# A change to a kernel

A Trainium2 kernel in Tile for eight cores. Each change is traced through the code before it is run; then its result is given, and at the end why.

## The inputs

From the reference program:

~~~python
kernel_name = 'mk_decoder_postln_d1_seqx_r8_ae8476'
~~~

The reference program's inputs, by name, type and shape, before any split over the cores:

~~~text
x: bfloat16 [16, 56, 128]
ctx_1024: bfloat16 [16, 1500, 128]
mask_1x1xSxS2_ff0: bfloat16 [1, 1, 56, 1500]
L0_attn_Wq: bfloat16 [128, 128]
L0_attn_bq: bfloat16 [128]
L0_attn_Wk: bfloat16 [128, 128]
L0_attn_bk: bfloat16 [128]
L0_attn_Wv: bfloat16 [128, 128]
L0_attn_bv: bfloat16 [128]
L0_attn_Wo: bfloat16 [128, 128]
L0_attn_bo: bfloat16 [128]
L0_attn_slopes: bfloat16 [16]
L0_xattn_Wq: bfloat16 [128, 128]
L0_xattn_bq: bfloat16 [128]
L0_xattn_Wk: bfloat16 [128, 128]
L0_xattn_bk: bfloat16 [128]
L0_xattn_Wv: bfloat16 [128, 128]
L0_xattn_bv: bfloat16 [128]
L0_xattn_Wo: bfloat16 [128, 128]
L0_xattn_bo: bfloat16 [128]
L0_ffn_shared_w1: bfloat16 [512, 128]
L0_ffn_shared_b1: bfloat16 [512]
L0_ffn_shared_w2: bfloat16 [128, 512]
L0_ffn_shared_b2: bfloat16 [128]
L0_ffn_router_w: bfloat16 [8, 128]
L0_ffn_router_b: bfloat16 [8]
L0_ffn_spec_w1: bfloat16 [8, 512, 128]
L0_ffn_spec_b1: bfloat16 [8, 512]
L0_ffn_spec_w2: bfloat16 [8, 128, 512]
L0_ffn_spec_b2: bfloat16 [8, 128]
~~~

## The kernel

This version passes the check below. Parts that the changes do not touch are left out, as marked.

~~~python
import math
import ml_dtypes
import numpy as np
import concourse.bass as bass
import concourse.tile as tile
from concourse import mybir
BF = mybir.dt.bfloat16
F32 = mybir.dt.float32
AF = mybir.ActivationFunctionType
ALU = mybir.AluOpType
AX = mybir.AxisListType
NB = 2
Q = 56
TOK = NB * Q
D = 128
KT = 12
KP = 125
SK = 1500
NE = 8
FF = 512
# ... lines 21 to 24 left out
def input_shard_spec():
    return {
        "x": (CORES, None, None),
        "ctx_1024": (CORES, None, None),
        "L0_ffn_spec_w1": (CORES, None, None),
        "L0_ffn_spec_w2": (CORES, None, None),
    }
def _tables():
    p = np.arange(128)
    own = ((p[:, None] % 64) // 8 == np.arange(8)[None, :]).astype(np.float32)
    kpos = np.zeros((128, 64), np.float32)
    lim = np.zeros((128, 2), np.float32)
    for base in (0, 64):
        kpos[base, :Q] = np.arange(Q) - (Q - 1)
        kpos[base + 1, :Q] = np.arange(Q)
        lim[base, 1] = 3e38
        lim[base + 1, 0] = -3e38
    m4 = ((p[:, None] % 32) // 8 == np.arange(4)[None, :]).astype(np.float32)
# ... lines 43 to 48 stand in the diff
    ins = {k: v[tuple(slice(None) for _ in v.shape)] for k, v in ins.items()}
    out = outs[0][:, :, :]
    bt_np = _tables()
    bt_d = nc.inline_tensor(bt_np, name="bt_tab")
    NBT = bt_np.shape[1]
    with (
        tc.sbuf_pool(name="cst", bufs=1) as cst,
        tc.sbuf_pool(name="wrk", bufs=1) as wrk,
        tc.sbuf_pool(name="prob", bufs=3) as prob,
        tc.manual_schedule(),
    ):
        psA_cm = tc.psum_pool(name="psA", bufs=1)
        psA = psA_cm.__enter__()
        def bank(slot, name, dtype=F32):
            return psA.tile([128, 512] if dtype == F32 else [128, 1024], dtype, name=name, tag=f"a{slot}", bufs=1)
        bt = cst.tile([128, NBT], BF, name="bt")
        x_sb = cst.tile([TOK, D], BF, name="x_sb")
        w1 = [cst.tile([128, D], BF, name=f"w1_{i}") for i in range(4)]
        w2 = [cst.tile([128, D], BF, name=f"w2_{i}") for i in range(4)]
        ctxT = [cst.tile([128, SK], BF, name=f"ctxT{b}") for b in range(NB)]
        ctxr = cst.tile([NB * REM, D], BF, name="ctxr")
        bcol = [cst.tile([128, 1], BF, name=f"bcol{i}") for i in range(6)]
        sl = cst.tile([128, 8], BF, name="sl")
        msk = cst.tile([2 * Q, SK // 2], BF, name="msk")
        mskt = cst.tile([128, 2 * KP], BF, name="mskt")
        rtw = cst.tile([NE, D], BF, name="rtw")
        shw1 = cst.tile([128, 4, D], BF, name="shw1")
        shw2 = cst.tile([128, FF], BF, name="shw2")
        spw1 = cst.tile([128, 4, D], BF, name="spw1")
        spw2 = cst.tile([128, FF], BF, name="spw2")
        zrow = cst.tile([128, 3, D], BF, name="zrow")
        b2m = cst.tile([128, D], BF, name="b2m")
        b1r = cst.tile([128, D], BF, name="b1r")
        ones = cst.tile([128, 32], BF, name="ones")
        one0 = cst.tile([128, TOK], BF, name="one0")
        epsc = cst.tile([128, 1], F32, name="epsc")
        mhalf = cst.tile([128, 1], F32, name="mhalf")
        xT = wrk.tile([128, NB, 64], BF, name="xT")
        v1 = wrk.tile([128, 16, NB, 9], BF, name="v1")
        combp = wrk.tile([128, 128], BF, name="combp")
        warmer = cst.tile([128, 512], BF, name="warmer")
        SP.dma_start(out=x_sb[:], in_=ins["x"].rearrange("b q d -> (b q) d"))
        ACT.dma_start(out=bt[:], in_=bt_d[:, :])
        SP.dma_start(out=w1[0][:], in_=ins["L0_attn_Wq"])
        ACT.dma_start(out=w1[1][:], in_=ins["L0_attn_Wk"])
        ACT.preload_act_table_set("natural_log_exp_and_others")
        SP.dma_start(out=w1[2][:], in_=ins["L0_attn_Wv"])
        SP.dma_start(out=w2[1][:], in_=ins["L0_xattn_Wk"])
        SP.dma_start_transpose(out=ctxT[0][:, :SK - REM], in_=ins["ctx_1024"][0, :SK - REM])
        ACT.dma_start(out=w1[3][:], in_=ins["L0_attn_Wo"])
        ACT.dma_start(out=w2[2][:], in_=ins["L0_xattn_Wv"])
        SP.dma_start(out=ctxr[:], in_=ins["ctx_1024"][:, SK - REM:])
        SP.dma_start(out=w2[0][:], in_=ins["L0_xattn_Wq"])
        for h in range(2):
            SP.dma_start(out=msk[Q * h:Q * h + Q], in_=ins["mask_1x1xSxS2_ff0"][0, 0, :, SK // 2 * h:SK // 2 * (h + 1)])
        SP.dma_start(out=spw1[:], in_=ins["L0_ffn_spec_w1"][0].rearrange("(c p) d -> p c d", c=4))
        SP.dma_start(out=spw2[:], in_=ins["L0_ffn_spec_w2"][0])
        SP.dma_start_transpose(out=ctxT[1][:, :SK - REM], in_=ins["ctx_1024"][1, :SK - REM])
        SP.dma_start(out=shw1[:], in_=ins["L0_ffn_shared_w1"].rearrange("(c p) d -> p c d", c=4))
        SP.dma_start(out=shw2[:], in_=ins["L0_ffn_shared_w2"])
        SP.dma_start(out=w2[3][:], in_=ins["L0_xattn_Wo"])
        for r in range(2):
            SP.dma_start(out=mskt[64 * r:64 * r + Q], in_=ins["mask_1x1xSxS2_ff0"][0, 0, :, SK - 2 * KP:])
        def bias_col(i, n):
            POOL.dma_start(out=bcol[i][:], in_=ins[n].unsqueeze(1))
        for r in range(2):
            POOL.dma_start(out=sl[64 * r:64 * r + 64, :],
                           in_=ins["L0_attn_slopes"][8 * r:8 * r + 8].unsqueeze(0).to_broadcast([64, 8]))
# ... lines 117 to 120 left out
        DVE.memset(zrow[:], 0.0)
        POOL.dma_start(out=zrow[0:1, 0], in_=ins["L0_attn_bo"].unsqueeze(0))
        slr = cst.tile([128, 8, Q], BF, name="slr")
        lim = bt[:, 200:202]
        POOL.tensor_scalar(out=slr[:], in0=sl[:].unsqueeze(2).to_broadcast([128, 8, Q]), scalar1=lim[:, 0:1],
# ... lines 126 to 129 left out
        DVE.memset(v1[:], 0.0)
        for b in range(NB):
            DVE.memset(v1[64 * b:64 * b + Q, :, b, 8:9], 1.0)
        DVE.memset(epsc[:], EPS)
        DVE.memset(one0[:], 0.0)
        DVE.memset(one0[0:1, :], 1.0)
        DVE.memset(b1r[:], 0.0)
        DVE.memset(b2m[:], 0.0)
        DVE.memset(combp[:], 0.0)
        DVE.memset(combp[:, 8:9], 1.0)
        DVE.memset(ones[:], 1.0)
        DVE.memset(mhalf[:], -0.5)
        DVE.memset(warmer[:], 0.0)
        POOL.dma_start(out=zrow[0:1, 1], in_=ins["L0_xattn_bo"].unsqueeze(0))
        POOL.dma_start(out=b2m[0:8], in_=ins["L0_ffn_spec_b2"])
        POOL.dma_start(out=b2m[8:9], in_=ins["L0_ffn_shared_b2"].unsqueeze(0))
        POOL.dma_start(out=zrow[0:1, 2, :NE], in_=ins["L0_ffn_router_b"].unsqueeze(0))
        POOL.dma_start(out=rtw[:], in_=ins["L0_ffn_router_w"])
        POOL.dma_start(out=b1r[0:4], in_=ins["L0_ffn_shared_b1"].rearrange("(c p) -> c p", c=4))
        POOL.dma_start(out=b1r[4:36], in_=ins["L0_ffn_spec_b1"].rearrange("e (c p) -> (e c) p", c=4))
        o = 0
        ident = bt[:, o:o + 128]; o += 128
        own8 = bt[:, o:o + 8]; o += 8
        kpos = bt[:, o:o + 64]; o += 64
        lim = bt[:, o:o + 2]; o += 2
        m4 = bt[:, o:o + 4]; o += 4
        eq = bt[:, o:o + Q]; o += Q
        def ln_stats(r, name):
            st = wrk.tile([TOK, 6], F32, name=name + "_st")
            mv = wrk.tile([TOK, 2], F32, name=name + "_mv")
            DVE.bn_stats(out=st[:], in_=r)
            DVE.bn_aggr(out=mv[:], in_=st[:])
            return mv
        def rstd_act(mv, name):
            rs = wrk.tile([TOK, 1], F32, name=name + "_rs")
            lv = wrk.tile([TOK, 1], F32, name=name + "_lv")
            ACT.activation(out=lv[:], in_=mv[:, 1:2], func=AF.Ln, bias=epsc[:TOK, 0:1])
            ACT.activation(out=rs[:], in_=lv[:], func=AF.Exp, scale=-0.5)
            return rs
        def rstd_pool(mv, name):
            rs = wrk.tile([TOK, 1], F32, name=name + "_rs")
            ve = wrk.tile([TOK, 1], F32, name=name + "_ve")
            DVE.tensor_scalar(out=ve[:], in0=mv[:, 1:2], scalar1=EPS, scalar2=None, op0=ALU.add)
            POOL.tensor_tensor(out=rs[:], in0=ve[:], in1=mhalf[:TOK], op=ALU.pow)
            return rs
        def normalise(mv, rs, r, o):
            DVE.tensor_scalar(out=o, in0=r, scalar1=mv[:, 0:1], scalar2=rs[:, 0:1], op0=ALU.subtract, op1=ALU.mult)
        def w_T(slot, w, name, evict):
            pt = bank(slot, name + "_p", BF)
# ... lines 179 to 186 left out
        def q_scale(qps, bias, name):
            qs = wrk.tile([128, TOK], BF, name=name + "_s")
            DVE.tensor_scalar(out=qs[:], in0=qps, scalar1=bias, scalar2=1.0 / math.sqrt(8.0), op0=ALU.add, op1=ALU.mult)
            return qs
        def q_block(qs, b, name):
            t = wrk.tile([128, 8, Q], BF, name=f"{name}_{b}")
            DVE.tensor_tensor(out=t[:], in0=qs[:, Q * b:Q * b + Q].unsqueeze(1).to_broadcast([128, 8, Q]),
                              in1=own[:], op=ALU.mult)
            return t
        def warm(slot, n, w=128):
            scratch = bank(slot, "scratch")
            for _ in range(n):
                PE.matmul(scratch[:, :w], ident, warmer[:, :w], start=True, stop=True)
        own = cst.tile([128, 8, Q], BF, name="own")
        k2 = [cst.tile([128, SK], BF, name=f"k2_{b}") for b in range(NB)]
        v2 = [cst.tile([KP, KT, D], BF, name=f"v2_{b}") for b in range(NB)]
        def keys(slot, b, h, evict):
            t = bank(slot, f"pk2_{b}{h}")
            PE.matmul(t[:, :500], wk2T, ctxT[b][:, 500 * h:500 * h + 500], start=True, stop=True)
            if evict == "act":
                ACT.activation(out=k2[b][:, 500 * h:500 * h + 500], in_=t[:, :500], func=AF.Identity, bias=bcol[3][:, 0:1])
            else:
                DVE.tensor_scalar(out=k2[b][:, 500 * h:500 * h + 500], in0=t[:, :500], scalar1=bcol[3][:, 0:1],
                                  scalar2=None, op0=ALU.add)
        def values_mm(b, h, t):
            for i in range(4):
                k = 4 * h + i
                PE.matmul(t[:KP, 128 * i:128 * i + 128], ctxT[b][:, KP * k:KP * k + KP], wv2T, start=True, stop=True)
        def values_out(b, h, t):
            DVE.tensor_copy(out=v2[b][:, 4 * h:4 * h + 4].rearrange("p t d -> p (t d)"), in_=t[:KP, :])
        px = bank(0, "px", BF)
        PE.transpose(px[:, :TOK], x_sb[:], ident[:TOK, :TOK])
        DVE.tensor_copy(out=xT[:, :, :Q], in_=px[:, :TOK].rearrange("p (b q) -> p b q", b=NB))
        wqT = w_T(1, w1[0], "wqT", by_dve)
        DVE.tensor_copy(out=own[:], in_=own8.unsqueeze(2).to_broadcast([128, 8, Q]))
        wkT = w_T(2, w1[1], "wkT", by_act)
        xTf = xT[:].rearrange("p b q -> p (b q)")
        pq = bank(4, "pq")
        PE.matmul(pq[:, :128], wqT, xTf, start=True, stop=True)
        pk = bank(5, "pk")
        PE.matmul(pk[:, :128], wkT, xTf, start=True, stop=True)
        kT = wrk.tile([128, NB, 64], BF, name="kT")
        qs1 = wrk.tile([128, NB, Q], BF, name="qs1")
        DVE.tensor_scalar(out=qs1[:], in0=pq[:, :128].rearrange("p (b q) -> p b q", b=NB)[:, :, :Q], scalar1=bcol[0][:, 0:1],
                          scalar2=1.0 / math.sqrt(8.0), op0=ALU.add, op1=ALU.mult)
        ACT.activation(out=kT[:].rearrange("p b q -> p (b q)"), in_=pk[:, :128], func=AF.Identity, bias=bcol[1][:, 0:1])
        qs1f = qs1[:].rearrange("p b q -> p (b q)")
        qb1 = [q_block(qs1f, b, "qb1") for b in range(NB)]
        wvT = w_T(3, w1[2], "wvT", by_act)
        s1 = [bank(6 + r, f"s1_{r}") for r in range(2)]
        def self_scores(b):
            for r in range(2):
                PE.matmul(s1[r][64 * b:64 * b + 64, :448], kT[64 * r:64 * r + 64, b],
                          qb1[b][64 * r:64 * r + 64].rearrange("p h q -> p (h q)"), start=True, stop=False)
        self_scores(0)
        pv = bank(0, "pv")
        PE.matmul(pv[:, :D], xTf, wvT, start=True, stop=True)
        self_scores(1)
        for r in range(2):
            for b in range(NB):
                PE.matmul(s1[r][64 * b:64 * b + 64, :448], kpos[64 * r:64 * r + 64, :],
                          slr[64 * r:64 * r + 64].rearrange("p h q -> p (h q)"), start=False, stop=True)
        for b in range(NB):
            DVE.tensor_copy(out=v1[64 * b:64 * b + Q, :, b, 0:8], in_=pv[64 * b:64 * b + Q, :D].rearrange("p (h d) -> p h d", d=8))
        p1 = wrk.tile([128, 2, 8, Q], BF, name="p1")
        for r in range(2):
            ACT.activation(out=p1[:, r].rearrange("p h q -> p (h q)"), in_=s1[r][:, :448], func=AF.Exp)
        wk2T = w_T(1, w2[1], "wk2T", by_dve)
        woT = w_T(2, w1[3], "woT", by_dve)
        prx = bank(3, "prx", BF)
        PE.transpose(prx[:, :NB * REM], ctxr[:], ident[:NB * REM, :NB * REM])
        for b in range(NB):
            DVE.tensor_copy(out=ctxT[b][:, SK - REM:], in_=prx[:, REM * b:REM * b + REM])
        wv2T = w_T(4, w2[2], "wv2T", by_dve)
        wq2T = w_T(0, w2[0], "wq2T", by_dve)
        pn = bank(5, "pn")
        for r in range(2):
            for h in range(8):
                e = 8 * r + h
                PE.matmul(pn[:Q, 18 * e:18 * e + 18], p1[:, r, h], v1[:, e].rearrange("p b n -> p (b n)"), start=True, stop=True)
        pn4 = pn[:Q, :288].rearrange("p (h b n) -> p h b n", h=16, b=NB)
        rd1 = wrk.tile([Q, 16, NB], F32, name="rd1")
        DVE.reciprocal(out=rd1[:], in_=pn4[:, :, :, 8])
        on1 = wrk.tile([Q, NB, 16, 8], BF, name="on1")
        DVE.tensor_tensor(out=on1[:].rearrange("p b h d -> p h b d"), in0=pn4[:, :, :, 0:8],
                          in1=rd1[:].unsqueeze(3).to_broadcast([Q, 16, NB, 8]), op=ALU.mult)
        keys(6, 0, 0, "act")
        keys(7, 0, 1, "act")
        pot = bank(2, "pot", BF)
        for b in range(NB):
            PE.transpose(pot[:, Q * b:Q * b + Q], on1[:, b].rearrange("p h d -> p (h d)"), ident[:Q, :Q])
        oT = wrk.tile([128, TOK], BF, name="oT")
        DVE.tensor_scalar(out=oT[:], in0=pot[:, :TOK], scalar1=bcol[2][:, 0:1], scalar2=None, op0=ALU.add)
        po1 = bank(3, "po1")
        PE.matmul(po1[:TOK, :D], ident[:TOK, :TOK], x_sb[:], start=True, stop=False)
        PE.matmul(po1[:TOK, :D], one0[:], zrow[:, 0], start=False, stop=False)
        keys(1, 0, 2, "act")
        PE.matmul(po1[:TOK, :D], oT[:], woT, start=False, stop=True)
        r1 = po1[:TOK, :D]
        mv1 = ln_stats(r1, "ln1")
        rs1 = rstd_act(mv1, "ln1")
        pm = bank(4, "pm", BF)
        for t in range(KT // 2):
            PE.transpose(pm[:KP, 128 * t:128 * t + 2 * Q], msk[:, KP * t:KP * t + KP], ident[:2 * Q, :2 * Q])
        em = cst.tile([KP, 2, KT // 2, Q], BF, name="em")
        ACT.activation(out=em[:].rearrange("p a t q -> p t a q"),
                       in_=pm[:KP, :768].rearrange("p (t c) -> p t c", t=KT // 2)[:, :, :2 * Q].rearrange("p t (a q) -> p t a q", a=2),
                       func=AF.Exp)
# ... lines 295 to 298 left out
        x1b = wrk.tile([TOK, D], BF, name="x1b")
        normalise(mv1, rs1, r1, x1b[:])
        px1 = bank(0, "px1", BF)
        PE.transpose(px1[:, :TOK], x1b[:], ident[:TOK, :TOK])
        x1T = wrk.tile([128, TOK], BF, name="x1T")
        DVE.tensor_copy(out=x1T[:], in_=px1[:, :TOK])
        keys(5, 1, 0, "act")
        pq2 = bank(1, "pq2")
        PE.matmul(pq2[:, :TOK], wq2T, x1T[:], start=True, stop=True)
        qs2 = q_scale(pq2[:, :TOK], bcol[4][:, 0:1], "qb2")
        qb2 = [q_block(qs2, 0, "qb2")]
        keys(0, 1, 1, "act")
        tv.append(bank(4, "pv2_2"))
        values_mm(0, 2, tv[2])
        warm(2, 3)
        values_out(0, 2, tv[2])
        x1 = wrk.tile([TOK, D], F32, name="x1")
        normalise(mv1, rs1, r1, x1[:])
# ... lines 317 to 322 stand in the diff
        NG = NB * 8
        probs, accs = {}, {}
        def scores(g):
            s2 = psX.tile([128, 3, 512], F32, name=f"s2_{g}", tag="sc", bufs=2)
            folded = g == NG - 1
            for k in range(3):
                u = 3 * g + k
                b, t, r = u // 24, (u % 24) // 2, u % 2
                if k == 0:
                    PE.matmul(s2[:, k, :256], ident, warmer[:, :256], start=True, stop=True)
                if folded:
                    PE.matmul(s2[:KP, k, :448], mskc[64 * r:64 * r + Q, KP * (t - KT + 2):KP * (t - KT + 2) + KP],
                              eqr[64 * r:64 * r + Q].rearrange("p h q -> p (h q)"), start=True, stop=False)
                PE.matmul(s2[:KP, k, :448], k2[b][64 * r:64 * r + 64, KP * t:KP * t + KP],
                          qb2[b][64 * r:64 * r + 64].rearrange("p h q -> p (h q)"), start=not folded, stop=True)
            p2 = prob.tile([KP, 3, 448], BF, name="p2", bufs=6)
            ACT.activation(out=p2[:], in_=s2[:KP, :, :448], func=AF.Exp)
            probs[g] = p2
        def masked(g):
# ... lines 342 to 344 left out
            p3 = prob.tile([KP, 3, 448], BF, name="p3", bufs=7)
            k = 0
            while k < 3:
# ... lines 348 to 350 left out
                DVE.tensor_tensor(out=p3[:, k:k + n].rearrange("p r (h q) -> p (r h) q", q=Q),
                                  in0=p2[:, k:k + n].rearrange("p r (h q) -> p (r h) q", q=Q),
                                  in1=em[:, t].unsqueeze(1).to_broadcast([KP, 8 * n, Q]), op=ALU.mult)
                k += n
            probs[g] = p3
        def pv_tile(b, t):
            if t == 0:
                accs[b] = psX.tile([128, 512], F32, name=f"a2_{b}", tag="sm", bufs=2)
            acc = accs[b]
            us = [24 * b + 2 * t + r for r in range(2)]
            ps = [probs[u // 3][:, u % 3] for u in us]
            for i in range(2):
                for g in range(4):
                    cs = slice((g % 2) * 224, (g % 2) * 224 + 224)
                    lhs = v2[b][:, t, 32 * g:32 * g + 32] if i == 0 else ones[:KP, :32]
                    PE.matmul(acc[32 * g:32 * g + 32, 224 * i:224 * i + 224], lhs, ps[g // 2][:, cs],
                              start=(t == 0 and i == 0), stop=(t == KT - 1), skip_group_check=True)
        own_w = cst.tile([128, 2 * FF], BF, name="own_w")
# ... lines 369 to 374 stand in the diff
        cc = cc_cm.__enter__()
        recv_w, recv_y = cc.sems
        late = {}
        def spare(name, dtype=F32):
            return psX.tile([128, 512] if dtype == F32 else [128, 1024], dtype, name=name, tag="sm", bufs=2)
        def expert_T(a, c2, dst, nm):
            pt = spare("pt_" + nm, BF)
            for c in range(4):
                PE.transpose(pt[:, 128 * c:128 * c + 128], a[:, c], ident)
                PE.transpose(pt[:, FF + 128 * c:FF + 128 * c + 128], c2[:, 128 * c:128 * c + 128], ident)
            DVE.tensor_copy(out=dst[:], in_=pt[:])
        def late_values(b, h):
            t = spare(f"pvl_{b}{h}")
            values_mm(b, h, t)
            values_out(b, h, t)
        def late_keys(b, h):
            t = spare(f"pkl_{b}{h}")
            PE.matmul(t[:, :500], wk2T, ctxT[b][:, 500 * h:500 * h + 500], start=True, stop=True)
            DVE.tensor_scalar(out=k2[b][:, 500 * h:500 * h + 500], in0=t[:, :500], scalar1=bcol[3][:, 0:1],
                              scalar2=None, op0=ALU.add)
        def small_weights():
            pt = spare("pt_w", BF)
            PE.transpose(pt[:, :NE], rtw[:], ident[:NE, :NE])
            PE.transpose(pt[:, 128:256], w2[3][:], ident)
            late["w"] = t = cst.tile([128, 256], BF, name="rt_wo2")
            DVE.tensor_copy(out=t[:, :NE], in_=pt[:, :NE])
            DVE.tensor_copy(out=t[:, 128:], in_=pt[:, 128:256])
            m4f = cst.tile([128, 4], F32, name="m4f")
            DVE.tensor_copy(out=m4f[:], in_=m4)
            late["wm"] = w2m = cst.tile([128, 4, D], BF, name="w2m")
            for j in range(4):
                POOL.tensor_scalar(out=w2m[:, j], in0=t[:, 128:], scalar1=m4f[:, j:j + 1], scalar2=1.0,
                                   op0=ALU.mult, op1=ALU.mult)
        bv2 = cst.tile([128, TOK], BF, name="bv2")
        POOL.tensor_copy(out=bv2[:], in_=bcol[5][:].to_broadcast([128, TOK]))
        eqr = cst.tile([128, 8, Q], BF, name="eqr")
# ... lines 411 to 416 stand in the diff
            elif g == 1:
                expert_T(spw1, spw2, own_w, "sp")
                late["inc_w"] = cc.remote_dma_broadcast_einops(all_w[:], own_w[:], remote_sem=recv_w,
                                                               repeat="R p f -> S p R f")
                for e in range(9):
                    POOL.tensor_copy(out=band[:, 4 * e:4 * e + 4],
                                     in_=ident[:, 4 * e:4 * e + 4].unsqueeze(2).to_broadcast([128, 4, TOK]))
            elif g == 2:
                qb2.append(q_block(qs2, 1, "qb2"))
            elif g in (3, 4, 5):
# ... lines 427 to 432 stand in the diff
                for r in range(2):
                    DVE.tensor_scalar(out=mskc[64 * r:64 * r + Q], in0=mskt[64 * r:64 * r + Q], scalar1=-3e38,
                                      scalar2=None, op0=ALU.max)
        rd2 = [wrk.tile([128, 224], F32, name=f"rd2_{b}") for b in range(NB)]
        def scale_rows(b):
            DVE.tensor_tensor(out=un2[:, :, b], in0=accs[b][:, 0:224].rearrange("p (j q) -> p j q", j=4),
                              in1=rd2[b][:].rearrange("p (j q) -> p j q", j=4), op=ALU.mult)
        scores(0)
        scores(1)
        for g in range(NG):
            if g + 2 < NG:
                scores(g + 2)
            after(g)
            if g == 0:
                masked(0)
            if g + 1 < NG:
                masked(g + 1)
            if g >= 2:
                lo = 3 * (g - 2) // 2
                for u in range(lo, 3 * (g - 1) // 2):
                    pv_tile(u // KT, u % KT)
            if 9 <= g < 13:
                c = g - 9
# ... lines 456 to 579 stand in the diff
~~~

## The check

Each version is built for the chip and then run in the instruction-level simulator with its race detector on. The run must end, and the outputs must be finite and agree with the reference within bounds. A version can fail by a data race, a semaphore race, a deadlock, NaN or inf, wrong values, a read of memory that it has not written, or a refusal by the build. The simulator fills memory that was never written with NaN and refuses most reads of bytes that still belong to an earlier tile. Tile gives a tile its slot at its first write; tiles of one tag take their slots in the order in which the code first writes them, while other ready work may be reordered; a deadlock over slots is found when the kernel is built.

## Change 1, to the kernel above

~~~diff
--- before.py
+++ after.py
@@ -43,6 +43,8 @@
     eq = (p[:, None] % 64 == np.arange(Q)[None, :]).astype(np.float32)
     bt = np.concatenate([np.eye(128, dtype=np.float32), own, kpos, lim, m4, eq], axis=1)
     return bt.astype(ml_dtypes.bfloat16)
+LO, HI = 1e-25, 1e20
+CHECKED = 2 * (2 * Q * (SK // 2) + 2 * 128 * 224 + Q * 32)
 def kernel(tc, ins, outs):
     nc = tc.nc
     PE, DVE, ACT, POOL, SP = nc.tensor, nc.vector, nc.scalar, nc.gpsimd, nc.sync
@@ -317,6 +319,117 @@
         for h in range(2):
             values_out(0, h, tv[h])
         psA_cm.__exit__(None, None, None)
+        def finish(r2, mv2, sfx, fast):
+            rs2 = rstd_act(mv2, "ln2" + sfx)
+            ACT.preload_act_table(AF.Gelu_apprx_tanh)
+            psF_cm = tc.psum_pool(name="psF" + sfx, bufs=1, reuse_waits="tile" if fast else "pool")
+            psF = psF_cm.__enter__()
+            def small(name, dtype=F32):
+                return psF.tile([128, 512] if dtype == F32 else [128, 1024], dtype, name=name, tag="sm", bufs=2)
+            groups = [[0], [1, 2], [3, 4], [5, 6], [7], [8]]
+            hp = {}
+            def h_bias(k):
+                hp[k] = psF.tile([128, 2, 512], F32, name=f"ph{k}", tag="h", bufs=3)
+                for i, e in enumerate(groups[k]):
+                    PE.matmul(hp[k][:, i, :448], b1r[:], band[:, 4 * e:4 * e + 4].rearrange("p c t -> p (c t)"),
+                              start=True, stop=False, skip_group_check=True)
+            def weights(e):
+                return sh_w[:] if e == 0 else all_w[:, e - 1]
+            def expert_h(k):
+                n = len(groups[k])
+                for i, e in enumerate(groups[k]):
+                    for c in range(4):
+                        PE.matmul(hp[k][:, i, TOK * c:TOK * c + TOK], weights(e)[:, 128 * c:128 * c + 128], x2T[:, 0],
+                                  start=False, stop=(c == 3), skip_group_check=True)
+                hg = wrk.tile([128, 2, 4, TOK], BF, name="hg" + sfx, bufs=4)
+                ACT.activation(out=hg[:, :n].rearrange("p n c t -> p n (c t)"), in_=hp[k][:, :n, :448], func=AF.Gelu_apprx_tanh)
+                return hg
+            def expert_y(k, hg):
+                py = small(f"py{k}")
+                for i, e in enumerate(groups[k]):
+                    ys = py[:TOK, D * i:D * i + D]
+                    for c in range(4):
+                        PE.matmul(ys, hg[:, i, c], weights(e)[:, FF + 128 * c:FF + 128 * c + 128],
+                                  start=(c == 0), stop=(c == 3 and e > 0))
+                    if e == 0:
+                        PE.matmul(ys, combT[:], b2m[:], start=False, stop=True)
+                for i, e in enumerate(groups[k]):
+                    ys = py[:TOK, D * i:D * i + D]
+                    if e == 0:
+                        DVE.tensor_tensor(out=accm[:], in0=ys, in1=x2[:], op=ALU.add)
+                    else:
+                        DVE.scalar_tensor_tensor(out=accm[:], in0=ys, scalar=comb[:, e - 1:e], in1=accm[:],
+                                                 op0=ALU.mult, op1=ALU.add)
+            for k in range(3):
+                h_bias(k)
+            x2b = wrk.tile([TOK, D], BF, name="x2b" + sfx)
+            normalise(mv2, rs2, r2, x2b[:])
+            px2 = small("px2", BF)
+            PE.transpose(px2[:, :TOK], x2b[:], ident[:TOK, :TOK])
+            x2T = wrk.tile([128, 2, TOK], BF, name="x2T" + sfx)
+            DVE.tensor_copy(out=x2T[:, 0], in_=px2[:, :TOK])
+            x2 = wrk.tile([TOK, D], F32, name="x2" + sfx)
+            normalise(mv2, rs2, r2, x2[:])
+            x2l = wrk.tile([TOK, D], BF, name="x2l" + sfx)
+            DVE.tensor_tensor(out=x2l[:], in0=x2[:], in1=x2b[:], op=ALU.subtract)
+            hgs = {0: expert_h(0)}
+            if fast:
+                cc.wait_inc(recv_w, late["inc_w"], acquire=[all_w[:]])
+            px3 = small("px3", BF)
+            PE.transpose(px3[:, :TOK], x2l[:], ident[:TOK, :TOK])
+            DVE.tensor_copy(out=x2T[:, 1], in_=px3[:, :TOK])
+            hgs[1] = expert_h(1)
+            plg = small("plg")
+            PE.matmul(plg[:TOK, :NE], one0[:], zrow[:, 2, :NE], start=True, stop=False)
+            for i in range(2):
+                PE.matmul(plg[:TOK, :NE], x2T[:, i], rtT, start=False, stop=(i == 1))
+            lg = wrk.tile([TOK, NE], F32, name="lg" + sfx)
+            DVE.tensor_copy(out=lg[:], in_=plg[:TOK, :NE])
+            top = wrk.tile([TOK, 8], F32, name="top" + sfx)
+            DVE.max(out=top[:], in_=lg[:])
+            hm = wrk.tile([TOK, 1], F32, name="hm" + sfx)
+            DVE.tensor_scalar(out=hm[:], in0=top[:, 0:1], scalar1=top[:, 1:2], scalar2=-0.5, op0=ALU.add, op1=ALU.mult)
+            th = wrk.tile([TOK, NE], F32, name="th" + sfx)
+            ACT.activation(out=th[:], in_=lg[:], func=AF.Tanh, bias=hm[:, 0:1])
+            DVE.memset(top[:, 2:8], 3e38)
+            rep = wrk.tile([TOK, NE], F32, name="rep" + sfx)
+            DVE.match_replace(out=rep[:], in_to_replace=top[:], in_values=lg[:], imm_value=3e38)
+            selm = wrk.tile([TOK, NE], F32, name="selm" + sfx)
+            DVE.tensor_scalar(out=selm[:], in0=rep[:], scalar1=3e38, scalar2=0.5, op0=ALU.is_equal, op1=ALU.mult)
+            comb = wrk.tile([TOK, NE], F32, name="comb" + sfx)
+            DVE.scalar_tensor_tensor(out=comb[:], in0=th[:], scalar=1.0, in1=selm[:], op0=ALU.add, op1=ALU.mult)
+            DVE.tensor_copy(out=combp[:TOK, 0:NE], in_=comb[:])
+            hgs[2] = expert_h(2)
+            h_bias(3)
+            pct = small("pct", BF)
+            PE.transpose(pct[:, :TOK], combp[:TOK], ident[:TOK, :TOK])
+            combT = wrk.tile([128, TOK], BF, name="combT" + sfx)
+            DVE.tensor_copy(out=combT[:], in_=pct[:, :TOK])
+            accm = wrk.tile([TOK, D], F32, name="accm" + sfx)
+            hgs[3] = expert_h(3)
+            expert_y(0, hgs[0])
+            expert_y(1, hgs[1])
+            h_bias(4)
+            hgs[4] = expert_h(4)
+            expert_y(2, hgs[2])
+            h_bias(5)
+            hgs[5] = expert_h(5)
+            flag = check_sum(small("pflag")) if fast else None
+            for k in range(3, 6):
+                expert_y(k, hgs[k])
+            mv3 = ln_stats(accm[:], "ln3" + sfx)
+            rs3 = rstd_pool(mv3, "ln3" + sfx)
+            normalise(mv3, rs3, accm[:], yb[:])
+            psF_cm.__exit__(None, None, None)
+            return flag
+        def project(po, xb, xl, un, ready):
+            PE.matmul(po[:TOK, :D], one0[:], zrow[:, 1], start=True, stop=False)
+            PE.matmul(po[:TOK, :D], bv2[:], wo2T, start=False, stop=False)
+            for t in (xb, xl):
+                PE.matmul(po[:TOK, :D], ident[:TOK, :TOK], t[:], start=False, stop=False)
+            ready()
+            for j in range(4):
+                PE.matmul(po[:TOK, :D], un[:, j].rearrange("p b q -> p (b q)"), w2m[:, j], start=False, stop=(j == 3))
         psX_cm = tc.psum_pool(name="psX", bufs=1, reuse_waits="tile")
         psX = psX_cm.__enter__()
         un2 = wrk.tile([128, 4, NB, Q], BF, name="un2")
@@ -369,6 +482,7 @@
         sh_w = cst.tile([128, 2 * FF], BF, name="sh_w")
         all_w = cst.tile([128, NE, 2 * FF], BF, name="all_w")
         ally = wrk.tile([TOK, 8, D], BF, name="ally")
+        yb = wrk.tile([TOK, D], BF, name="yb")
         DVE.tensor_copy(out=all_w[0:1, 0, 0:1], in_=ctxT[0][0:1, 0:1])
         DVE.tensor_copy(out=all_w[0:1, 0, 0:1], in_=ctxT[1][0:1, 0:1])
         cc_cm = tc.collective(replica_groups=GROUPS, shared_outs=[all_w[:], ally[:]], sems=2)
@@ -411,6 +525,30 @@
         POOL.tensor_copy(out=eqr[:], in_=eq.unsqueeze(1).to_broadcast([128, 8, Q]))
         band = cst.tile([128, 36, TOK], BF, name="band")
         mskc = cst.tile([128, 2 * KP], BF, name="mskc")
+        good = [wrk.tile([128, w], BF, name=f"good{i}") for i, w in enumerate((SK // 2, 224, 224, 32))]
+        tmp = [wrk.tile([128, w], BF, name=f"tmp{i}") for i, w in enumerate((SK // 2, 224, 224, 32))]
+        def count(i, x, tests):
+            p, w = x.shape
+            g, a = good[i][:p, :w], tmp[i][:p, :w]
+            for k, (v, op) in enumerate(tests):
+                POOL.tensor_scalar(out=a if k else g, in0=x, scalar1=v, scalar2=1.0, op0=op, op1=ALU.mult)
+                if k:
+                    POOL.tensor_tensor(out=g, in0=g, in1=a, op=ALU.add)
+        def check_mask():
+            count(0, msk[:], ((20.0, ALU.is_le), (-40.0, ALU.is_ge), (-1000.0, ALU.is_le)))
+        def check_rows(i, rd):
+            count(i, rd, ((HI, ALU.is_le), (LO, ALU.is_ge)))
+        def check_sum(t):
+            h = SK // 4
+            ops = [(good[0][:2 * Q, :h], 2 * Q, h), (good[0][:2 * Q, h:], 2 * Q, h), (good[1][:], 128, 224),
+                   (good[2][:], 128, 224), (good[3][:Q], Q, 32)]
+            for i, (g, p, w) in enumerate(ops):
+                PE.matmul(t[:32, :w], ones[:p, :32], g, start=(i == 0), stop=(i == len(ops) - 1), skip_group_check=True)
+            tot = wrk.tile([1, 1], F32, name="tot")
+            DVE.tensor_reduce(out=tot[:], in_=t[0:1, :h], axis=AX.X, op=ALU.add)
+            flag = wrk.tile([1, 1], mybir.dt.int32, name="flag")
+            DVE.tensor_scalar(out=flag[:], in0=tot[:], scalar1=-1.0, scalar2=float(CHECKED), op0=ALU.mult, op1=ALU.add)
+            return flag
         def after(g):
             if g == 0:
                 late_keys(1, 2)
@@ -427,6 +565,11 @@
                 late_values(1, g - 3)
             elif g == 6:
                 small_weights()
+                x1l = wrk.tile([TOK, D], BF, name="x1l")
+                DVE.tensor_tensor(out=x1l[:], in0=x1[:], in1=x1b[:], op=ALU.subtract)
+                late["x1l"] = x1l
+                check_mask()
+                check_rows(3, rd1[:].rearrange("p h b -> p (h b)"))
             elif g == 7:
                 expert_T(shw1, shw2, sh_w, "sh")
             elif g == 12:
@@ -456,124 +599,163 @@
                 DVE.reciprocal(out=rd2[0][:, 56 * c:56 * c + 56], in_=accs[0][:, 224 + 56 * c:224 + 56 * c + 56])
                 if g == 12:
                     scale_rows(0)
+                    check_rows(1, rd2[0][:])
         for u in range(3 * (NG - 2) // 2, 3 * NG // 2):
             pv_tile(u // KT, u % KT)
         ld2 = wrk.tile([128, 224], F32, name="ld2")
         ACT.activation(out=ld2[:], in_=accs[1][:, 224:448], func=AF.Ln)
         ACT.activation(out=rd2[1][:], in_=ld2[:], func=AF.Exp, scale=-1.0)
-        scale_rows(1)
+        po2 = psX.tile([128, 512], F32, name="po2", tag="sm", bufs=2)
         wo2T, rtT, w2m = late["w"][:, 128:], late["w"][:, :NE], late["wm"]
-        inc_w = late["inc_w"]
-        po2 = psX.tile([128, 512], F32, name="po2", tag="sm", bufs=2)
-        PE.matmul(po2[:TOK, :D], one0[:], zrow[:, 1], start=True, stop=False)
-        PE.matmul(po2[:TOK, :D], bv2[:], wo2T, start=False, stop=False)
-        for j in range(4):
-            PE.matmul(po2[:TOK, :D], un2[:, j].rearrange("p b q -> p (b q)"), w2m[:, j], start=False, stop=(j == 3))
+        project(po2, x1b, late["x1l"], un2, lambda: scale_rows(1))
+        check_rows(2, rd2[1][:])
+        mv2 = ln_stats(po2[:TOK, :D], "ln2")
         r2 = wrk.tile([TOK, D], F32, name="r2")
-        DVE.tensor_tensor(out=r2[:], in0=po2[:TOK, :D], in1=x1[:], op=ALU.add)
-        mv2 = ln_stats(r2[:], "ln2")
-        rs2 = rstd_act(mv2, "ln2")
-        ACT.preload_act_table(AF.Gelu_apprx_tanh)
+        DVE.tensor_copy(out=r2[:], in_=po2[:TOK, :D])
         psX_cm.__exit__(None, None, None)
-        psF_cm = tc.psum_pool(name="psF", bufs=1, reuse_waits="tile")
-        psF = psF_cm.__enter__()
-        def small(name, dtype=F32):
-            return psF.tile([128, 512] if dtype == F32 else [128, 1024], dtype, name=name, tag="sm", bufs=2)
-        groups = [[0], [1, 2], [3, 4], [5, 6], [7], [8]]
-        hp = {}
-        def h_bias(k):
-            hp[k] = psF.tile([128, 2, 512], F32, name=f"ph{k}", tag="h", bufs=3)
-            for i, e in enumerate(groups[k]):
-                PE.matmul(hp[k][:, i, :448], b1r[:], band[:, 4 * e:4 * e + 4].rearrange("p c t -> p (c t)"),
-                          start=True, stop=False, skip_group_check=True)
-        def weights(e):
-            return sh_w[:] if e == 0 else all_w[:, e - 1]
-        def expert_h(k):
-            n = len(groups[k])
-            for i, e in enumerate(groups[k]):
-                for c in range(4):
-                    PE.matmul(hp[k][:, i, TOK * c:TOK * c + TOK], weights(e)[:, 128 * c:128 * c + 128], x2T[:, 0],
-                              start=False, stop=(c == 3), skip_group_check=True)
-            hg = wrk.tile([128, 2, 4, TOK], BF, name="hg", bufs=4)
-            ACT.activation(out=hg[:, :n].rearrange("p n c t -> p n (c t)"), in_=hp[k][:, :n, :448], func=AF.Gelu_apprx_tanh)
-            return hg
-        def expert_y(k, hg):
-            py = small(f"py{k}")
-            for i, e in enumerate(groups[k]):
-                ys = py[:TOK, D * i:D * i + D]
-                for c in range(4):
-                    PE.matmul(ys, hg[:, i, c], weights(e)[:, FF + 128 * c:FF + 128 * c + 128],
-                              start=(c == 0), stop=(c == 3 and e > 0))
-                if e == 0:
-                    PE.matmul(ys, combT[:], b2m[:], start=False, stop=True)
-            for i, e in enumerate(groups[k]):
-                ys = py[:TOK, D * i:D * i + D]
-                if e == 0:
-                    DVE.tensor_tensor(out=accm[:], in0=ys, in1=x2[:], op=ALU.add)
-                else:
-                    DVE.scalar_tensor_tensor(out=accm[:], in0=ys, scalar=comb[:, e - 1:e], in1=accm[:],
-                                             op0=ALU.mult, op1=ALU.add)
-        for k in range(3):
-            h_bias(k)
-        x2b = wrk.tile([TOK, D], BF, name="x2b")
-        normalise(mv2, rs2, r2[:], x2b[:])
-        px2 = small("px2", BF)
-        PE.transpose(px2[:, :TOK], x2b[:], ident[:TOK, :TOK])
-        x2T = wrk.tile([128, 2, TOK], BF, name="x2T")
-        DVE.tensor_copy(out=x2T[:, 0], in_=px2[:, :TOK])
-        x2 = wrk.tile([TOK, D], F32, name="x2")
-        normalise(mv2, rs2, r2[:], x2[:])
-        x2l = wrk.tile([TOK, D], BF, name="x2l")
-        DVE.tensor_tensor(out=x2l[:], in0=x2[:], in1=x2b[:], op=ALU.subtract)
-        hgs = {0: expert_h(0)}
-        cc.wait_inc(recv_w, inc_w, acquire=[all_w[:]])
-        px3 = small("px3", BF)
-        PE.transpose(px3[:, :TOK], x2l[:], ident[:TOK, :TOK])
-        DVE.tensor_copy(out=x2T[:, 1], in_=px3[:, :TOK])
-        hgs[1] = expert_h(1)
-        plg = small("plg")
-        PE.matmul(plg[:TOK, :NE], one0[:], zrow[:, 2, :NE], start=True, stop=False)
-        for i in range(2):
-            PE.matmul(plg[:TOK, :NE], x2T[:, i], rtT, start=False, stop=(i == 1))
-        lg = wrk.tile([TOK, NE], F32, name="lg")
-        DVE.tensor_copy(out=lg[:], in_=plg[:TOK, :NE])
-        top = wrk.tile([TOK, 8], F32, name="top")
-        DVE.max(out=top[:], in_=lg[:])
-        hm = wrk.tile([TOK, 1], F32, name="hm")
-        DVE.tensor_scalar(out=hm[:], in0=top[:, 0:1], scalar1=top[:, 1:2], scalar2=-0.5, op0=ALU.add, op1=ALU.mult)
-        th = wrk.tile([TOK, NE], F32, name="th")
-        ACT.activation(out=th[:], in_=lg[:], func=AF.Tanh, bias=hm[:, 0:1])
-        DVE.memset(top[:, 2:8], 3e38)
-        rep = wrk.tile([TOK, NE], F32, name="rep")
-        DVE.match_replace(out=rep[:], in_to_replace=top[:], in_values=lg[:], imm_value=3e38)
-        selm = wrk.tile([TOK, NE], F32, name="selm")
-        DVE.tensor_scalar(out=selm[:], in0=rep[:], scalar1=3e38, scalar2=0.5, op0=ALU.is_equal, op1=ALU.mult)
-        comb = wrk.tile([TOK, NE], F32, name="comb")
-        DVE.scalar_tensor_tensor(out=comb[:], in0=th[:], scalar=1.0, in1=selm[:], op0=ALU.add, op1=ALU.mult)
-        DVE.tensor_copy(out=combp[:TOK, 0:NE], in_=comb[:])
-        hgs[2] = expert_h(2)
-        h_bias(3)
-        pct = small("pct", BF)
-        PE.transpose(pct[:, :TOK], combp[:TOK], ident[:TOK, :TOK])
-        combT = wrk.tile([128, TOK], BF, name="combT")
-        DVE.tensor_copy(out=combT[:], in_=pct[:, :TOK])
-        accm = wrk.tile([TOK, D], F32, name="accm")
-        hgs[3] = expert_h(3)
-        expert_y(0, hgs[0])
-        expert_y(1, hgs[1])
-        h_bias(4)
-        hgs[4] = expert_h(4)
-        expert_y(2, hgs[2])
-        h_bias(5)
-        hgs[5] = expert_h(5)
-        for k in range(3, 6):
-            expert_y(k, hgs[k])
-        mv3 = ln_stats(accm[:], "ln3")
-        rs3 = rstd_pool(mv3, "ln3")
-        yb = wrk.tile([TOK, D], BF, name="yb")
-        normalise(mv3, rs3, accm[:], yb[:])
+        def with_maximum():
+            psB_cm = tc.psum_pool(name="psB", bufs=8)
+            psB = psB_cm.__enter__()
+            def pb(name, dtype=F32):
+                return psB.tile([128, 512] if dtype == F32 else [128, 1024], dtype, name=name, tag="b", bufs=8)
+            mskf = wrk.tile([128, SK], BF, name="mskf")
+            identf = wrk.tile([128, 128], F32, name="identf")
+            DVE.tensor_copy(out=identf[:], in_=ident)
+            rows = wrk.tile([128, 128], BF, name="rows")
+            DVE.memset(rows[:], 0.0)
+            shift = wrk.tile([128, NB, 896], BF, name="shift")
+            DVE.memset(shift[:], 0.0)
+            for r in range(2):
+                DVE.memset(rows[64 * r:64 * r + 3], 1.0)
+                SP.dma_start(out=mskf[64 * r:64 * r + Q], in_=ins["mask_1x1xSxS2_ff0"][0, 0])
+                DVE.tensor_scalar(out=mskf[64 * r:64 * r + Q], in0=mskf[64 * r:64 * r + Q], scalar1=-3e38,
+                                  scalar2=None, op0=ALU.max)
+            def set_shift(mx, p, parts, nm):
+                pt = [pb(f"pt{nm}{i}") for i in range(2)]
+                for j in range(7):
+                    PE.transpose(pt[j // 4][:, 128 * (j % 4):128 * (j % 4) + p], mx[:, 128 * j:128 * j + 128], identf[:p, :p])
+                for b, (lo, hi) in parts.items():
+                    m7 = wrk.tile([128, 7], F32, name=f"m7{nm}{b}")
+                    for i, n in ((0, 4), (1, 3)):
+                        DVE.tensor_reduce(out=m7[:, 4 * i:4 * i + n], axis=AX.X, op=ALU.max,
+                                          in_=pt[i][:, :].rearrange("p (j k) -> p j k", k=128)[:, :n, lo:hi])
+                    DVE.tensor_scalar(out=m7[:], in0=m7[:], scalar1=-1.0, scalar2=None, op0=ALU.mult)
+                    pieces = wrk.tile([128, 3, 7], BF, name=f"pieces{nm}{b}")
+                    for i in range(3):
+                        DVE.tensor_copy(out=pieces[:, i], in_=m7[:])
+                        if i < 2:
+                            DVE.tensor_tensor(out=m7[:], in0=m7[:], in1=pieces[:, i], op=ALU.subtract)
+                    pr = pb(f"pr{nm}{b}", BF)
+                    PE.transpose(pr[:21, :128], pieces[:].rearrange("p i j -> p (i j)"), ident)
+                    flat = wrk.tile([21, 128], BF, name=f"flat{nm}{b}")
+                    DVE.tensor_copy(out=flat[:], in_=pr[:21, :128])
+                    hop = nc.dram_tensor(f"hop_{nm}{b}", [3, 896], BF)
+                    SP.dma_start(out=hop[:, :].rearrange("i (j k) -> (i j) k", j=7), in_=flat[:])
+                    for r in range(2):
+                        SP.dma_start(out=shift[64 * r:64 * r + 3, b], in_=hop[:, :])
+            def self_f(name, last):
+                s = [pb(f"{name}{r}") for r in range(2)]
+                for r in range(2):
+                    for b in range(NB):
+                        PE.matmul(s[r][64 * b:64 * b + 64, :448], kT[64 * r:64 * r + 64, b],
+                                  qb1[b][64 * r:64 * r + 64].rearrange("p h q -> p (h q)"), start=True, stop=False)
+                        PE.matmul(s[r][64 * b:64 * b + 64, :448], kpos[64 * r:64 * r + 64, :],
+                                  slr[64 * r:64 * r + 64].rearrange("p h q -> p (h q)"), start=False, stop=not last)
+                        if last:
+                            PE.matmul(s[r][64 * b:64 * b + 64, :448], rows[64 * r:64 * r + 64, :64],
+                                      shift[64 * r:64 * r + 64, b, 448 * r:448 * r + 448], start=False, stop=True)
+                return s
+            s = self_f("sa", False)
+            mxs = wrk.tile([128, 2, 448], F32, name="mxs")
+            for r in range(2):
+                DVE.tensor_copy(out=mxs[:, r], in_=s[r][:, :448])
+            set_shift(mxs[:].rearrange("p r c -> p (r c)"), 128, {b: (64 * b, 64 * b + Q) for b in range(NB)}, "s")
+            s = self_f("sb", True)
+            pf = wrk.tile([128, 2, 8, Q], BF, name="pf")
+            for r in range(2):
+                ACT.activation(out=pf[:, r].rearrange("p h q -> p (h q)"), in_=s[r][:, :448], func=AF.Exp)
+            pn = pb("pnf")
+            for e in range(16):
+                PE.matmul(pn[:Q, 18 * e:18 * e + 18], pf[:, e // 8, e % 8], v1[:, e].rearrange("p b n -> p (b n)"),
+                          start=True, stop=True)
+            pn4 = pn[:Q, :288].rearrange("p (h b n) -> p h b n", h=16, b=NB)
+            rdf = wrk.tile([Q, 16, NB], F32, name="rdf")
+            DVE.reciprocal(out=rdf[:], in_=pn4[:, :, :, 8])
+            onf = wrk.tile([Q, NB, 16, 8], BF, name="onf")
+            DVE.tensor_tensor(out=onf[:].rearrange("p b h d -> p h b d"), in0=pn4[:, :, :, 0:8],
+                              in1=rdf[:].unsqueeze(3).to_broadcast([Q, 16, NB, 8]), op=ALU.mult)
+            pot = pb("potf", BF)
+            for b in range(NB):
+                PE.transpose(pot[:, Q * b:Q * b + Q], onf[:, b].rearrange("p h d -> p (h d)"), ident[:Q, :Q])
+            oTf = wrk.tile([128, TOK], BF, name="oTf")
+            DVE.tensor_scalar(out=oTf[:], in0=pot[:, :TOK], scalar1=bcol[2][:, 0:1], scalar2=None, op0=ALU.add)
+            po = pb("pof")
+            PE.matmul(po[:TOK, :D], ident[:TOK, :TOK], x_sb[:], start=True, stop=False)
+            PE.matmul(po[:TOK, :D], one0[:], zrow[:, 0], start=False, stop=False)
+            PE.matmul(po[:TOK, :D], oTf[:], woT, start=False, stop=True)
+            mv = ln_stats(po[:TOK, :D], "ln1f")
+            rs = rstd_act(mv, "ln1f")
+            xb, xl = (wrk.tile([TOK, D], BF, name=n) for n in ("x1bf", "x1lf"))
+            xf = wrk.tile([TOK, D], F32, name="x1f")
+            normalise(mv, rs, po[:TOK, :D], xb[:])
+            normalise(mv, rs, po[:TOK, :D], xf[:])
+            DVE.tensor_tensor(out=xl[:], in0=xf[:], in1=xb[:], op=ALU.subtract)
+            pxf = pb("pxf", BF)
+            PE.transpose(pxf[:, :TOK], xb[:], ident[:TOK, :TOK])
+            xTf = wrk.tile([128, TOK], BF, name="xTf")
+            DVE.tensor_copy(out=xTf[:], in_=pxf[:, :TOK])
+            pqf = pb("pqf")
+            PE.matmul(pqf[:, :TOK], wq2T, xTf[:], start=True, stop=True)
+            qsf = q_scale(pqf[:, :TOK], bcol[4][:, 0:1], "qf")
+            qbf = [q_block(qsf, b, "qbf") for b in range(NB)]
+            unf = wrk.tile([128, 4, NB, Q], BF, name="unf")
+            def cross_f(b, t, r, last):
+                s = pb(f"sc{b}{t}{r}{last}")
+                PE.matmul(s[:KP, :448], k2[b][64 * r:64 * r + 64, KP * t:KP * t + KP],
+                          qbf[b][64 * r:64 * r + 64].rearrange("p h q -> p (h q)"), start=True, stop=False)
+                PE.matmul(s[:KP, :448], mskf[64 * r:64 * r + Q, KP * t:KP * t + KP],
+                          eqr[64 * r:64 * r + Q].rearrange("p h q -> p (h q)"), start=False, stop=not last)
+                if last:
+                    PE.matmul(s[:KP, :448], rows[64 * r:64 * r + 64, :KP],
+                              shift[64 * r:64 * r + 64, b, 448 * r:448 * r + 448], start=False, stop=True)
+                return s
+            for b in range(NB):
+                mx = wrk.tile([KP, 2, 448], F32, name=f"mx{b}")
+                for t in range(KT):
+                    for r in range(2):
+                        s = cross_f(b, t, r, False)
+                        if t == 0:
+                            DVE.tensor_copy(out=mx[:, r], in_=s[:KP, :448])
+                        else:
+                            DVE.tensor_tensor(out=mx[:, r], in0=s[:KP, :448], in1=mx[:, r], op=ALU.max)
+                set_shift(mx[:].rearrange("p r c -> p (r c)"), KP, {b: (0, KP)}, "c")
+                acc = pb(f"accf{b}")
+                for t in range(KT):
+                    pc = prob.tile([KP, 2, 448], BF, name="pcf", bufs=2)
+                    for r in range(2):
+                        s = cross_f(b, t, r, True)
+                        ACT.activation(out=pc[:, r], in_=s[:KP, :448], func=AF.Exp)
+                    for i in range(2):
+                        for g in range(4):
+                            cs = slice((g % 2) * 224, (g % 2) * 224 + 224)
+                            lhs = v2[b][:, t, 32 * g:32 * g + 32] if i == 0 else ones[:KP, :32]
+                            PE.matmul(acc[32 * g:32 * g + 32, 224 * i:224 * i + 224], lhs, pc[:, g // 2, cs],
+                                      start=(t == 0 and i == 0), stop=(t == KT - 1), skip_group_check=True)
+                rdc = wrk.tile([128, 224], F32, name=f"rdc{b}")
+                DVE.reciprocal(out=rdc[:], in_=acc[:, 224:448])
+                DVE.tensor_tensor(out=unf[:, :, b], in0=acc[:, 0:224].rearrange("p (j q) -> p j q", j=4),
+                                  in1=rdc[:].rearrange("p (j q) -> p j q", j=4), op=ALU.mult)
+            po2f = pb("po2f")
+            project(po2f, xb, xl, unf, lambda: None)
+            r2f = wrk.tile([TOK, D], F32, name="r2f")
+            DVE.tensor_copy(out=r2f[:], in_=po2f[:TOK, :D])
+            psB_cm.__exit__(None, None, None)
+            finish(r2f[:], ln_stats(r2f[:], "ln2f"), "_f", False)
+        flag = finish(r2[:], mv2, "", True)
+        bad = nc.values_load(flag[0:1, 0:1], min_val=0, max_val=CHECKED)
+        with tc.If(bad > -1):
+            with_maximum()
         inc_y = cc.remote_dma_broadcast_einops(ally[:], yb[:], remote_sem=recv_y, repeat="R p f -> S p R f")
         cc.wait_inc(recv_y, inc_y, acquire=[ally[:]])
         cc_cm.__exit__(None, None, None)
         SP.dma_start(out=out.rearrange("b q d -> (b q) d").rearrange("(r t) d -> t r d", r=8), in_=ally[:])
-        psF_cm.__exit__(None, None, None)
~~~

### Trace

1. The hunks, in order.
 - Constants `LO`, `HI` and `CHECKED`.
 - The tail becomes `finish(r2, mv2, sfx, fast)`: pool `psF`+sfx, tags `sm` (2 x 1 bank) and `h` (3 x 2 banks). `project` is new.
 - `yb` moves up.
 - `good`/`tmp` tiles, `count`, `check_mask`, `check_rows` and `check_sum` are added.
 - At g == 6: `x1l`, the mask check and the `rd1` check. At g == 12: the `rd2[0]` check.
 - The tail calls `project`, copies `r2`, and adds `with_maximum` (pool `psB`, 8 banks, DRAM tensors `hop_*`). It then calls `finish`, `values_load` and `tc.If(bad > -1)`, and closes with the broadcast.

2. The branch. `bad` is loaded with `min_val=0`, so `bad > -1` holds for every legal value. The fallback therefore runs on every core after the fast path and overwrites `yb`. Its result must be correct by itself. This computes the same function, so it is not a stub.

3. The flag. `CHECKED = 2*(112*750 + 2*128*224 + 56*32) = 2*(84000+57344+1792) = 286272`, below 2^24.
 - A mask entry of 0 passes `<= 20` and `>= -40` and fails `<= -1000`, giving 2. A large negative entry passes the first and third, giving 2. Each normal reciprocal gives 2. Good inputs give a flag of 0, inside the declared range.
 - `good[0]` is written over `[:112,:750]`, `good[1]` and `good[2]` over 128 x 224, `good[3]` over `[:56,:32]`. `check_sum` reads exactly those regions.
 - Its first matmul has `start` over columns 0:375; the later ones add within those columns. The reduce reads row 0, columns 0:375.
 - All POOL operands are `msk`, `rd1`, `rd2`, `good` and `tmp`, all in SBUF. Values up to 3 are exact in bf16. Closed.

4. The residual. `po2` now gathers `x1b` and `x1l` through `ident`. `x1l = x1 - x1b` is written at g == 6, after both sources. The `po2` group starts with `start=True` on `one0`, and only the last j has `stop`. `ready()` writes `un2[:, :, 1]` before the four `w2m` matmuls read it.
 - Slot question: `po2` is written before `scale_rows(1)` reads `accs[1]`. Can two `sm` slots hold this? `accs[0]` is last read at g == 12 by the reciprocal and `scale_rows(0)`, so `po2` takes that slot beside `accs[1]`. No cycle.

5. `finish`, fast call. The `sm` order is px2, px3, plg, pct, py0, py1, py2, pflag, py3, py4, py5. `pflag` needs py1's slot, which `accm` updates on DVE release; its own reader is a DVE reduce coded before py3's readers. No tile waits on a later one. `psF` takes 2 + 6 = 8 banks, and `psX` is exited first.
 - The closures use `rtT`, `wo2T`, `w2m`, `late["inc_w"]` and `yb`, all assigned before the first call.

6. `psB`: eight one-bank slots, opened after `psF` exits and closed before `psF_f` opens. In the cross loop, at t = 0 two score tiles are written and exponentiated, then `acc` is first written and held. At t = 6 and t = 11, two more score tiles rotate through the other seven slots. `set_shift` takes pt0, pt1 and then pr, with no long-lived tile except those whose readers come earlier. No slot deadlock.
 - Row tiles: r = 0 and r = 1 go to separate score tiles, hence separate banks. The Trainium skill's PSUM page warns that two row tiles must not write one bank at once; here each keeps its own bank.

7. Self scores. `mxs` copies all 128 partitions of s. Partitions 56..63 and 120..127 come from the padded columns of `kT`, already computed in the passing code; whether `xT`'s padding is cleared lies in omitted lines. The reduce takes only 64b:64b+56.
 - For j = 0, 3, 6 the transposes land in pt[0] columns 0 and 384 and pt[1] column 256. The reduce uses n = 4 and n = 3, so `m7` columns 0..6 are all filled. For the cross call p = 125 and lo:hi = 0:125, so columns 125..127 of each block are never read.
 - `pieces` rows i*7+j, transposed, give `flat[(i j), k]`; `hop[i, 128j+k]` matches the flat index 448r+c of the 896 columns. Three bf16 parts of the negated maximum are summed through `rows`, which is 1 in three partitions of each half and 0 elsewhere. `shift` is cleared before its three rows are loaded. The arithmetic is sound.

8. Masked cross scores. `mskf` is loaded at 0..55 and 64..119, clamped at -3e38, and read only there. `eqr` is one-hot, so the sum stays finite. Subtracting a column maximum gives exponents at most about 0, so `acc` denominators are at least near 1. Heads and columns match the fast path: `pc[:, g // 2, cs]` equals `ps[g//2][:, cs]`.
 - `pn` uses `v1`, whose padded rows are zero, so padded keys add nothing.

9. The DRAM hop. `SP.dma_start(out=hop...)` is followed by `SP.dma_start(out=shift..., in_=hop...)`. The Trainium skill's DMA page says that two DMAs of one engine are not ordered and that the reader must wait for the first one's semaphore. Does a wait exist? Both are traced inside the tile context, which derives waits from accesses; `hop` comes from `nc.dram_tensor`, not from a pool. Nothing printed excludes it from that tracking and nothing proves it included. Each b and call has its own `hop` name, so no reuse hazard is added. This stays the main doubt.

10. Reuse of `shift`. Self matmuls read `shift[:, b]` before the cross `set_shift` rewrites it. It is a wrk tile, so the write-after-read is tracked. The cross b = 1 write touches another index than the b = 0 reads.

11. Lifetime and space. `kT`, `qb1`, `slr`, `v1`, `k2`, `v2`, `eqr`, `x_sb`, `band` and `all_w` are single-buffer tiles with their own names in pools still open; `woT` and `wq2T` come from `w_T`, whose body is partly omitted. `all_w` was acquired in the fast call.
 - Large new SBUF: `mskf` 3000, `shift` 3584, `mxs` 3584, two `mx` 7168, `pcf` 3584, second `hg` 7168, `good` and `tmp` near 5000 bytes, others each smaller. With `p2` 16128, `p3` 18816, `all_w` 16384, `band` 8064, `k2`/`v2`/`ctxT` about 18 KB and the rest, the total stays far below 208 KiB.

12. Operand legality. The fp32 transposes use fp32 `identf` and fp32 PSUM; bf16 ones use `ident` and bf16 PSUM. Each DVE op has at most one PSUM tensor. POOL never touches PSUM; `rstd_pool` reads SBUF. Two SBUF inputs start in the same quadrant throughout.

13. The end. `yb` is written by both `finish` calls and sent once, after the If. `recv_w` is waited once, outside it; `recv_y` once. Neither of these two semaphores is used conditionally.

14. Weighing. No certain fault was found. The riskiest new access is the read of `hop` after its DMA write, which rests on the context's derived wait; if that were absent, a data race would come first. The slot orders, shapes and shift arithmetic close, with `self_f`, `cross_f` and `set_shift` consistent in their 896-column index. The forecast is a pass with that one reservation.

Verdict before the run: it passes the check (chance of passing: 70 in 100).

### Result

The version passed the check.

## Why change 1 passed

A near version deadlocked:

~~~text
concourse.bass_interp.DeadlockException: Deadlock detected!
Core 0, ins I-856, BassTilePoolBoundary (release boundary of pool psX) from kernel.py::613 deadlocked waiting for instruction I-884, InstTensorScalarPtr from kernel.py::178 to complete in instruction I-856
Core 0, ins I-856, BassTilePoolBoundary (release boundary of pool psX) from kernel.py::613 deadlocked waiting for instruction I-2300, BassTileRelease from test.py::544 to start in instruction I-856
Core 0, ins I-866, BassTilePoolBoundary (alloc boundary of pool psF) from kernel.py::327 deadlocked waiting for instruction I-856, BassTilePoolBoundary (release boundary of pool psX) from kernel.py::613 to start in instruction I-866
[cut]
~~~

From that version to this one:

~~~diff
--- before.py
+++ after.py
@@ -320,6 +320,5 @@
             values_out(0, h, tv[h])
         psA_cm.__exit__(None, None, None)
-        def finish(r2, sfx, fast):
-            mv2 = ln_stats(r2, "ln2" + sfx)
+        def finish(r2, mv2, sfx, fast):
             rs2 = rstd_act(mv2, "ln2" + sfx)
             ACT.preload_act_table(AF.Gelu_apprx_tanh)
@@ -611,4 +610,7 @@
         project(po2, x1b, late["x1l"], un2, lambda: scale_rows(1))
         check_rows(2, rd2[1][:])
+        mv2 = ln_stats(po2[:TOK, :D], "ln2")
+        r2 = wrk.tile([TOK, D], F32, name="r2")
+        DVE.tensor_copy(out=r2[:], in_=po2[:TOK, :D])
         psX_cm.__exit__(None, None, None)
         def with_maximum():
@@ -648,8 +650,8 @@
                     flat = wrk.tile([21, 128], BF, name=f"flat{nm}{b}")
                     DVE.tensor_copy(out=flat[:], in_=pr[:21, :128])
+                    hop = nc.dram_tensor(f"hop_{nm}{b}", [3, 896], BF)
+                    SP.dma_start(out=hop[:, :].rearrange("i (j k) -> (i j) k", j=7), in_=flat[:])
                     for r in range(2):
-                        for i in range(3):
-                            SP.dma_start(out=shift[64 * r + i:64 * r + i + 1, b].rearrange("o (j k) -> o j k", j=7),
-                                         in_=flat[7 * i:7 * i + 7].unsqueeze(0))
+                        SP.dma_start(out=shift[64 * r:64 * r + 3, b], in_=hop[:, :])
             def self_f(name, last):
                 s = [pb(f"{name}{r}") for r in range(2)]
@@ -749,6 +751,6 @@
             DVE.tensor_copy(out=r2f[:], in_=po2f[:TOK, :D])
             psB_cm.__exit__(None, None, None)
-            finish(r2f[:], "_f", False)
-        flag = finish(po2[:TOK, :D], "", True)
+            finish(r2f[:], ln_stats(r2f[:], "ln2f"), "_f", False)
+        flag = finish(r2[:], mv2, "", True)
         bad = nc.values_load(flag[0:1, 0:1], min_val=0, max_val=CHECKED)
         with tc.If(bad > -1):
~~~

The riskiest place is the hand-over of `po2` from `psX` to `finish`. `po2` lives in `psX`, which is closed by `psX_cm.__exit__(None, None, None)` before `finish` opens `psF`. This version reads `po2` only above that exit: `mv2 = ln_stats(po2[:TOK, :D], "ln2")` and `DVE.tensor_copy(out=r2[:], in_=po2[:TOK, :D])`. The two `normalise` calls in `finish` that take `r2` then read an SBUF tile; the third reads `accm`.

The near version passed `po2[:TOK, :D]` itself into `finish`. Its message, printed in part, gives these links: the psX release boundary I-856 waits for I-884, an InstTensorScalarPtr, to complete, and for the release I-2300. The psF alloc boundary I-866 waits for I-856. Line 178 is the `DVE.tensor_scalar` of `normalise`, so I-884 is one of the two `normalise` calls in `finish` that read `po2`; the message does not say which. Both are coded behind the psF opening, so the boundary waits for a reader that comes after it. The rule, from code and message: under `tc.manual_schedule()`, a reader of a pool's tile must not be coded on its engine behind an instruction that uses a later pool's tile when that later pool's opening waits on that reader.

The diff also replaces the direct `flat` to `shift` copies with a hop through `hop`. The printed lines of the message do not name it; this run passed with the race detector on.

On a chip. No chip run of this version is shown, and a pass in the simulator leaves that open.

The trace in hindsight. The forecast was right, but the deciding place got little: step 5 says "`psX` is exited first" and step 4 traces `po2` slots, yet neither checks that `po2`'s last reads stand above the exit. Step 9's doubt about `hop` is settled for the simulator only: the run ended with no race reported. Step 4 "`x1l = x1 - x1b` is written at g == 6, after both sources" holds. Step 3's sum, 286272, recounts correctly. Step 7 rested on left-out lines about `xT` padding, and step 11 on `w_T`'s body.

To carry over. When a change moves a tail into a function that opens a new PSUM pool, check that every read of the old pool's tiles is coded before that pool's exit, or copied to SBUF first.
